# A change to a kernel

A Trainium2 kernel in Tile for eight cores. Each change is traced through the code before it is run; then its result is given, and at the end why.

## The inputs

From the reference program:

~~~python
kernel_name = 'mk_xattn_ffn_d1_seqx_r4_22bbc0'
~~~

The reference program's inputs, by name, type and shape, before any split over the cores:

~~~text
x: bfloat16 [8, 256, 512]
ctx_2048: bfloat16 [8, 256, 512]
L0_xattn_ssm_kernel: bfloat16 [32, 512]
L0_xattn_D: bfloat16 [32]
L0_ffn_sw1: bfloat16 [682, 512]
L0_ffn_sw2: bfloat16 [512, 682]
L0_ffn_sw3: bfloat16 [682, 512]
L0_ffn_ew1: bfloat16 [8, 682, 512]
L0_ffn_ew2: bfloat16 [8, 512, 682]
L0_ffn_ew3: bfloat16 [8, 682, 512]
L0_ffn_wr: bfloat16 [8, 512]
~~~

## The kernel

This version passes the check below.

~~~python
import concourse.bass as bass
from concourse import mybir
from concourse.kernels.custom_comms.operand import DstId, remote_transfer
from concourse.libnrt import PhysicalAddress, get_dma_mask_from_physical
from concourse.masks import make_identity
from concourse.replica_groups import logical_to_physical_core_id
F32 = mybir.dt.float32
BF = mybir.dt.bfloat16
FH = mybir.dt.float16
U32 = mybir.dt.uint32
ACT = mybir.ActivationFunctionType
ALU = mybir.AluOpType
GROUPS = [list(range(8))]
C = 96
NI = C // 16
W = C // 2
HD = 682
HT = [(i * 128, min(128, HD - i * 128)) for i in range(6)]
EPS = 1e-5
def input_shard_spec():
    ax = ("core_a", "core_b", "hbm")
    return {
        "x": (None, ax, None),
        "ctx_2048": (None, ax, None),
        "L0_xattn_ssm_kernel": (ax, None),
        "L0_xattn_D": (ax,),
        "L0_ffn_ew1": (ax, None, None),
        "L0_ffn_ew2": (ax, None, None),
        "L0_ffn_ew3": (ax, None, None),
    }
def shifted(t, lt, h):
    a = t[:]
    return bass.AP(a.tensor, a.offset + lt * 512 + h * 16, [a.ap[0], [1, 8], [64, 8], [1, 8]])
def unshifted(t, lt, h):
    a = t[:]
    return bass.AP(a.tensor, a.offset + lt * 512 + h * 16, [a.ap[0], [0, 8], [64, 8], [1, 8]])
def flip(a, n):
    w = a.ap[-1][1] // n
    return bass.AP(a.tensor, a.offset + w - 1, [a.ap[0], [w, n], [-1, w]] if n > 1 else [a.ap[0], [-1, w]])
def kernel(tc, ins, outs):
    nc = tc.nc
    ET = mybir.EngineType
    with tc.manual_schedule(engines={ET.PE, ET.DVE, ET.Activation, ET.Pool, ET.SP}):
        _body(tc, nc, ins, outs)
def _body(tc, nc, ins, outs):
    x, ctx = ins["x"], ins["ctx_2048"]
    kern, dd, wr = ins["L0_xattn_ssm_kernel"], ins["L0_xattn_D"], ins["L0_ffn_wr"]
    out = outs[0]
    V, A, G, T = nc.vector, nc.scalar, nc.gpsimd, nc.tensor
    with (
        tc.sbuf_pool(name="cst", bufs=1) as cst,
        tc.sbuf_pool(name="big", bufs=1) as big,
        tc.sbuf_pool(name="wrk", bufs=3) as wrk,
        tc.tile_pool(name="dram", bufs=1, space=bass.MemoryType.DRAM) as dram,
        tc.psum_pool(name="ps", bufs=4) as psp,
        tc.psum_pool(name="pa", bufs=1) as pap,
    ):
        def ps(shape, dt_=F32):
            return psp.tile(shape, dt_, name="ps", tag="ps")
        ctx_sb = big.tile([128, 2, 512], BF, name="ctx_sb")
        x_sb = big.tile([128, 2, 512], BF, name="x_sb")
        S = big.tile([128, 4, 512], BF, name="S")
        kd = dram.tile([4, 256], BF, name="kd")
        zz = cst.tile([128, 128], BF, name="zz")
        dbc = cst.tile([128, 4], BF, name="dbc")
        wr_sb = cst.tile([8, 512], BF, name="wr_sb")
        warm = cst.tile([128, 1], F32, name="warm")
        mhalf = cst.tile([128, 2], F32, name="mhalf")
        V.memset(warm[:], 0.0)
        V.memset(zz[:], 0.0)
        V.memset(mhalf[:], -0.5)
        A.activation(warm[:], warm[:], ACT.Silu)
        A.dma_start(out=kd[:, 128:256], in_=kern[:, 0:128])
        nc.sync.dma_start(out=ctx_sb[:], in_=ctx[:, :, :].flatten_outer_dims().rearrange("(t p) l -> p t l", t=2))
        A.dma_start(out=kd[:, 0:128], in_=zz[0:4, :])
        nc.sync.dma_start(out=x_sb[:], in_=x[:, :, :].flatten_outer_dims().rearrange("(t p) l -> p t l", t=2))
        A.dma_start(out=dbc[:], in_=dd[:].unsqueeze(0).to_broadcast([128, 4]))
        ka = kern[:, :]
        kda = kd[:]
        A.dma_start(out=S[:, :, 0:128], in_=bass.AP(kda.tensor, kda.offset + 1, [[1, 128], [256, 4], [1, 128]]))
        A.dma_start(out=S[:, :, 128:512], in_=bass.AP(ka.tensor, ka.offset + 1, [[1, 128], [512, 4], [1, 384]]))
        nc.sync.dma_start(out=wr_sb[:], in_=wr[:, :])
        ident = cst.tile([128, 128], BF, name="ident")
        make_identity(nc, ident[:])
        identh = cst.tile([128, 128], FH, name="identh")
        anti = cst.tile([128, 128], BF, name="anti")
        antid = cst.tile([128, 4, 128], BF, name="antid")
        V.tensor_copy(identh[:], ident[:])
        V.tensor_copy(flip(anti[:], 1), ident[:])
        wT = {}
        for pre in ("s", "e"):
            w1, w3, w2 = ((ins["L0_ffn_sw1"], ins["L0_ffn_sw3"], ins["L0_ffn_sw2"]) if pre == "s"
                          else (ins["L0_ffn_ew1"][0], ins["L0_ffn_ew3"][0], ins["L0_ffn_ew2"][0]))
            t1 = big.tile([128, 4, 640], BF, name="w1" + pre)
            t3 = big.tile([128, 4, 640], BF, name="w3" + pre)
            tc_ = big.tile([128, 4, 128], BF, name="wc" + pre)
            t2 = big.tile([128, 6, 512], BF, name="w2" + pre)
            nc.sync.dma_start_transpose(t1[:], w1[0:640, :])
            nc.sync.dma_start_transpose(t3[:], w3[0:640, :])
            nc.sync.dma_start_transpose(tc_[:, :, 0:64], w1[HD - 64:HD, :])
            nc.sync.dma_start_transpose(tc_[:, :, 64:128], w3[HD - 64:HD, :])
            nc.sync.dma_start_transpose(t2[:, 0:5, :], w2[:, 0:640])
            nc.sync.dma_start_transpose(t2[:, 5, :], w2[:, HD - 128:HD])
            wT[pre] = (t1, t3, tc_, t2)
        kx = big.tile([128, 128, 16], BF, name="kx")
        qx = big.tile([128, 128, 16], FH, name="qx")
        q_sb = big.tile([128, 2, 512], FH, name="q_sb")
        cf = big.tile([128, 2, 512], BF, name="cf")
        KV = big.tile([128, 2, 4, 4, 256], BF, name="KV")
        P = big.tile([128, 2, 4, 8, 4, 4, 8], BF, name="P")
        st = wrk.tile([128, 2, 6], F32, name="st")
        mv = wrk.tile([128, 2, 2], F32, name="mv")
        ve = wrk.tile([128, 2], F32, name="ve")
        rs = wrk.tile([128, 2], F32, name="rs")
        def heat(n):
            w_ = ps([128, 128])
            for _ in range(n):
                T.matmul(w_[:], zz[:], zz[:], start=True, stop=True)
        def kext(t, lt, h, sh):
            a = kx[:]
            return bass.AP(a.tensor, a.offset + lt * 512 + t * 256 + h * 16, [a.ap[0], [sh, 8], [64, 4], [1, 8]])
        def kv(eng, t, mt):
            for h in range(4):
                eng.tensor_tensor(KV[:, t, mt, h, :].rearrange("p (d b j) -> p d b j", d=8, b=4),
                                  kext(t, mt, h, 0), kext(t, mt, h, 1), ALU.mult)
        def q_bn(t):
            V.bn_stats(st[:, t, :], x_sb[:, t, :])
        def q_rs(t):
            V.bn_aggr(mv[:, t, :], st[:, t, :])
            V.tensor_scalar_add(ve[:, t:t + 1], mv[:, t, 1:2], EPS)
            G.tensor_tensor(rs[:, t:t + 1], ve[:, t:t + 1], mhalf[:, 0:1], ALU.pow)
        def q_apply(t):
            V.tensor_scalar(q_sb[:, t, :], x_sb[:, t, :], mv[:, t, 0:1], rs[:, t:t + 1], ALU.subtract, ALU.mult)
        def q_trans(t):
            p = ps([128, 4, 128], FH)
            for lt in range(4):
                T.transpose(p[:, lt, :], q_sb[:, t, lt * 128:(lt + 1) * 128], identh[:])
            qv = qx[:].rearrange("p (a t g) j -> p a t g j", a=4, t=2)
            pv = p[:].rearrange("p a (g j) -> p a g j", j=8)
            for s in (slice(0, 1), slice(1, 4)):
                A.copy(qv[:, s, t, :, 0:8], pv[:, s])
                A.copy(qv[:, s, t, :, 8:15], qv[:, s, t, :, 0:7])
        heat(30)
        for t in range(2):
            V.tensor_copy(flip(cf[:, t, :], 4), ctx_sb[:, t, :].rearrange("p (a l) -> p a l", a=4))
        G.tensor_tensor(antid[:], anti[:].unsqueeze(1).to_broadcast([128, 4, 128]),
                        dbc[:].unsqueeze(2).to_broadcast([128, 4, 128]), ALU.mult)
        pk = [ps([128, 2, 256], BF) for _ in range(2)]
        for lt in range(4):
            for t in range(2):
                T.transpose(pk[lt // 2][:, lt % 2, t * 128:(t + 1) * 128], cf[:, t, lt * 128:(lt + 1) * 128], ident[:])
        heat(14)
        q_bn(0)
        def pkv(lt):
            return pk[lt // 2][:, lt % 2, :].rearrange("p (g j) -> p g j", j=8)
        V.tensor_copy(kx[:, 0:32, 0:8], pkv(0))
        A.copy(kx[:, 0:32, 8:15], kx[:, 0:32, 0:7])
        V.tensor_copy(kx[:, 32:64, 0:8], pkv(1))
        A.copy(kx[:, 32:64, 8:15], kx[:, 32:64, 0:7])
        A.copy(kx[:, 64:128, 0:8], pk[1][:].rearrange("p a (g j) -> p (a g) j", j=8))
        A.copy(kx[:, 64:128, 8:15], kx[:, 64:128, 0:7])
        q_rs(0)
        tri = cst.tile([128, 128], BF, name="tri")
        ones = cst.tile([128, 128], BF, name="ones")
        iota_x = cst.tile([128, C, 8], FH, name="iota_x")
        iota8 = cst.tile([128, 8], F32, name="iota8")
        G.memset(tri[:], 1.0)
        G.affine_select(out=tri[:], in_=tri[:], compare_op=ALU.is_gt, fill=0.0, base=0, pattern=[[1, 128]], channel_multiplier=-1)
        G.memset(ones[:], 1.0)
        G.iota(iota_x[:], pattern=[[1, C], [0, 8]], base=1, channel_multiplier=0, allow_small_or_imprecise_dtypes=True)
        G.iota(iota8[:], pattern=[[1, 8]], base=0, channel_multiplier=0, allow_small_or_imprecise_dtypes=True)
        kv(V, 0, 0)
        V.tensor_add(S[:, :, 0:128], S[:, :, 0:128], antid[:])
        q_apply(0)
        kv(G, 0, 3)
        hs = big.tile([128, 6, 256], BF, name="hs")
        hT = big.tile([128, 6, NI, 8, 16], BF, name="hT")
        accA = [pap.tile([128, 512], F32, name="accA%d" % t, tag="a%d" % t) for t in range(2)]
        accB = [pap.tile([128, 128], F32, name="accB%d" % t) for t in range(2)]
        def conv(t, lt, hp, off=False):
            y = ps([128, 2, 256])
            for k in range(2):
                h = 2 * hp + k
                for mt in range(lt + 1):
                    dl = lt - mt
                    rhs = KV[:, t, mt, h, :]
                    T.matmul(y[:, k, :], S[:, h, dl * 128:dl * 128 + 128], rhs, start=(mt == 0), stop=(mt == lt))
            if off:
                yb = wrk.tile([128, 2, 256], BF, name="yb")
                A.copy(yb[:], y[:])
            for k in range(2):
                h = 2 * hp + k
                qa = qx[:]
                qs = bass.AP(qa.tensor, qa.offset + lt * 512 + t * 256 + h * 16, [qa.ap[0], [1, 8], [64, 4], [1, 8]])
                src_ = (yb if off else y)[:, k, :].rearrange("p (d b j) -> p d b j", d=8, b=4)
                V.tensor_tensor(P[:, t, lt, :, :, h, :], src_, qs, ALU.mult)
        def xadd(t):
            T.matmul(accA[t][:, 0:384], ident[:], x_sb[:, t, 0:384], start=True, stop=False)
            T.matmul(accB[t][:], ident[:], x_sb[:, t, 384:512], start=True, stop=False)
        def dsum(t, lt):
            sl = accA[t][:, lt * 128:(lt + 1) * 128] if lt < 3 else accB[t][:]
            for d in range(8):
                lh = P[:, t, lt, d].rearrange("p b h j -> p (b h j)")
                T.matmul(sl, lh, ident[:], start=False, stop=(d == 7 and lt >= 2))
        st2 = wrk.tile([128, 2, 2, 6], F32, name="st2")
        mv2 = wrk.tile([128, 2, 2], F32, name="mv2")
        ve2 = wrk.tile([128, 2], F32, name="ve2")
        rs2 = wrk.tile([128, 2], F32, name="rs2")
        nm2 = wrk.tile([128, 2], F32, name="nm2")
        xs = big.tile([128, 2, 8, 4, W], FH, name="xs")
        xr = big.tile([128, 2, 8, 4, W], FH, name="xr")
        xn = big.tile([128, 2, 512], FH, name="xn")
        xnT = big.tile([128, 2, 4, 128], FH, name="xnT")
        x1 = big.tile([128, 2, 512], F32, name="x1")
        def ln2_a(t):
            V.bn_stats(st2[:, t, 0, :], accA[t][:, 0:384])
        def ln2_b(t):
            V.bn_stats(st2[:, t, 1, :], accB[t][:])
            V.bn_aggr(mv2[:, t, :], st2[:, t, :, :])
            V.tensor_scalar_add(ve2[:, t:t + 1], mv2[:, t, 1:2], EPS)
            G.tensor_tensor(rs2[:, t:t + 1], ve2[:, t:t + 1], mhalf[:, 0:1], ALU.pow)
        def ln2_c(t):
            V.scalar_tensor_tensor(nm2[:, t:t + 1], mv2[:, t, 0:1], -1.0, rs2[:, t:t + 1], ALU.mult, ALU.mult)
            V.tensor_scalar(xn[:, t, 0:384], accA[t][:, 0:384], mv2[:, t, 0:1], rs2[:, t:t + 1], ALU.subtract, ALU.mult)
            A.activation(xn[:, t, 384:512], accB[t][:], ACT.Identity, bias=nm2[:, t:t + 1], scale=rs2[:, t:t + 1])
        def ln2_t(t):
            p = ps([128, 4, 128], FH)
            for lt in range(4):
                T.transpose(p[:, lt, :], xn[:, t, lt * 128:(lt + 1) * 128], identh[:])
            V.tensor_copy(xnT[:, t], p[:])
        def x1copy(t):
            A.copy(x1[:, t, 0:384], accA[t][:, 0:384])
            A.copy(x1[:, t, 384:512], accB[t][:])
        mx = wrk.tile([128, 2, 8], F32, name="mx")
        mi = wrk.tile([128, 2, 8], U32, name="mi")
        oh = wrk.tile([128, 2, 2, 8], BF, name="oh")
        M = wrk.tile([128, 2, 8], BF, name="M")
        pos = wrk.tile([128, 2, 8], FH, name="pos")
        th = wrk.tile([128, 2, 8], F32, name="th")
        nml = wrk.tile([128, 2], F32, name="nml")
        gates = wrk.tile([128, 2, 8], FH, name="gates")
        oht = big.tile([128, 2, C, 8], FH, name="oht")
        pg = big.tile([128, 2, NI, 8, 16], FH, name="pg")
        PGT = big.tile([128, NI, 256], FH, name="PGT")
        wrT = cst.tile([128, 4, 8], BF, name="wrT")
        def logits(t):
            pl = ps([128, 8])
            for lt in range(4):
                T.matmul(pl[:], xnT[:, t, lt, :], wrT[:, lt, :], start=(lt == 0), stop=(lt == 3))
            V.max(mx[:, t, :], pl[:])
            V.max_index(mi[:, t, :], mx[:, t, :], pl[:])
            V.tensor_tensor(oh[:, t], iota8[:].unsqueeze(1).to_broadcast([128, 2, 8]),
                            mi[:, t, 0:2].unsqueeze(2).to_broadcast([128, 2, 8]), ALU.is_equal)
            V.tensor_add(M[:, t, :], oh[:, t, 0, :], oh[:, t, 1, :])
            return pl
        def gate_th(t, pl):
            V.tensor_add(nml[:, t:t + 1], mx[:, t, 0:1], mx[:, t, 1:2])
            V.tensor_scalar_mul(nml[:, t:t + 1], nml[:, t:t + 1], -0.5)
            A.activation(th[:, t, :], pl[:], ACT.Tanh, bias=nml[:, t:t + 1])
        def gate_g(t):
            V.tensor_scalar(th[:, t, :], th[:, t, :], 0.5, 0.5, ALU.mult, ALU.add)
            V.tensor_mul(gates[:, t, :], th[:, t, :], M[:, t, :])
        def position(t):
            pp = ps([128, 8])
            T.matmul(pp[:], tri[:], M[:, t, :], start=True, stop=(t == 0))
            if t:
                T.matmul(pp[:], ones[:], M[:, 0, :], start=False, stop=True)
            V.scalar_tensor_tensor(pos[:, t, :], pp[:], 1.0, M[:, t, :], ALU.add, ALU.mult)
        def onehot(t, c0, c1):
            V.tensor_tensor(oht[:, t, c0:c1, :], iota_x[:, c0:c1, :],
                            pos[:, t, :].unsqueeze(1).to_broadcast([128, c1 - c0, 8]), ALU.is_equal)
        def pgm(t):
            V.tensor_tensor(pg[:, t].rearrange("p i e c -> p i c e"), oht[:, t].rearrange("p (i c) e -> p i c e", c=16),
                            gates[:, t, :].unsqueeze(1).unsqueeze(1).to_broadcast([128, NI, 16, 8]), ALU.mult)
        def up_s(t, un, pool):
            t1, t3, tc_, _ = wT["s"]
            hts = ((0, 1), (2, 3), (4,))[un]
            n = len(hts) * 128
            pu = ps([128, 2, 128])
            pv = ps([128, 2, 128])
            sl = wrk.tile([128, 2, 128], BF, name="sls")
            vb = wrk.tile([128, 2, 128], BF, name="vb")
            for w_, p_ in ((t1, pu), (t3, pv)):
                for k, ht in enumerate(hts):
                    for dt_ in range(4):
                        T.matmul(p_[:, k, :], w_[:, dt_, ht * 128:(ht + 1) * 128], xnT[:, t, dt_, :], start=(dt_ == 0), stop=(dt_ == 3))
            if un == 2:
                for dt_ in range(4):
                    T.matmul(pv[:, 1, :], tc_[:, dt_, :], xnT[:, t, dt_, :], start=(dt_ == 0), stop=(dt_ == 3))
            k = len(hts)
            ts = slice(t * 128, (t + 1) * 128)
            A.activation(sl[:, 0:k, :], pu[:, 0:k, :], ACT.Silu)
            if un == 2:
                A.activation(sl[64:128, 1, :], pv[0:64, 1, :], ACT.Silu)
            src_ = pv
            if pool:
                A.copy(vb[:, 0:k, :], pv[:, 0:k, :])
                if un == 2:
                    A.copy(vb[64:128, 1, :], pv[64:128, 1, :])
                src_ = vb
            e_ = G if pool else V
            e_.tensor_tensor(hs[:, hts[0]:hts[0] + k, ts], src_[:, 0:k, :], sl[:, 0:k, :], ALU.mult)
            if un == 2:
                e_.tensor_tensor(hs[64:128, 5, ts], src_[64:128, 1, :], sl[64:128, 1, :], ALU.mult)
        pf = {}
        def acc_mm(t, lhsT, rhs, first=False, last=False):
            if t not in pf:
                pf[t] = pap.tile([128, 512], F32, name="pf%d" % t, tag="a%d" % t)
            T.matmul(pf[t][:], lhsT, rhs, start=first, stop=last)
        def down_s(t, h0, h1):
            for ht in range(h0, h1):
                acc_mm(t, hs[:, ht, t * 128:(t + 1) * 128], wT["s"][3][:, ht, :], ht == 0)
        q_trans(0)
        conv(0, 0, 0)
        kv(V, 0, 1)
        conv(0, 0, 1, True)
        xadd(0)
        conv(0, 1, 0)
        kv(V, 0, 2)
        conv(0, 1, 1, True)
        kv(G, 1, 1)
        q_bn(1)
        conv(0, 2, 0)
        dsum(0, 0)
        q_rs(1)
        conv(0, 2, 1, True)
        dsum(0, 1)
        q_apply(1)
        kv(V, 1, 0)
        conv(0, 3, 0)
        q_trans(1)
        dsum(0, 2)
        xadd(1)
        conv(0, 3, 1, True)
        kv(G, 1, 2)
        ln2_a(0)
        conv(1, 0, 0, True)
        conv(1, 0, 1, True)
        dsum(0, 3)
        kv(G, 1, 3)
        conv(1, 1, 0, True)
        ln2_b(0)
        conv(1, 1, 1, True)
        dsum(1, 0)
        p = ps([128, 4, 8], BF)
        for lt in range(4):
            T.transpose(p[:, lt, :], wr_sb[:, lt * 128:(lt + 1) * 128], ident[0:8, 0:8])
        A.copy(wrT[:], p[:])
        ln2_c(0)
        conv(1, 2, 0, True)
        conv(1, 2, 1, True)
        ln2_t(0)
        x1copy(0)
        dsum(1, 1)
        conv(1, 3, 0, True)
        pl0 = logits(0)
        dsum(1, 2)
        G.memset(hs[0:64, 5, :], 0.0)
        G.memset(hT[0:64, 5, :, :, :], 0.0)
        for pre in ("s", "e"):
            G.memset(wT[pre][3][0:128 - (HD - 640), 5, :], 0.0)
        conv(1, 3, 1, True)
        ln2_a(1)
        gate_th(0, pl0)
        position(0)
        up_s(0, 0, True)
        dsum(1, 3)
        ln2_b(1)
        onehot(0, 0, C)
        up_s(0, 1, True)
        ln2_c(1)
        up_s(0, 2, True)
        ln2_t(1)
        x1copy(1)
        down_s(0, 0, 2)
        pl1 = logits(1)
        down_s(0, 2, 4)
        position(1)
        onehot(1, 0, W)
        down_s(0, 4, 6)
        onehot(1, W, C)
        gate_g(0)
        gate_th(1, pl1)
        with tc.collective(replica_groups=GROUPS, shared_outs=[xr[:]], sems=2) as cc:
            for hf in range(2):
                for dt_ in range(4):
                    p = ps([128, 8, W])
                    for t in range(2):
                        rhs = oht[:, t, hf * W:(hf + 1) * W, :].rearrange("p c e -> p e c")
                        T.matmul(p[:], xn[:, t, dt_ * 128:(dt_ + 1) * 128], rhs, start=(t == 0), stop=(t == 1))
                    (A.copy if dt_ % 2 else V.tensor_copy)(xs[:, hf, :, dt_, :], p[:])
                inc = cc.remote_dma_broadcast_einops(
                    xr[:, hf].rearrange("p s a c -> p s (a c)"), xs[:, hf].rearrange("p s a c -> p s (a c)"),
                    remote_sem=cc.sems[hf], rearrange="R p S f -> S p R f")
                cc.wait_inc(cc.sems[hf], inc, acquire=[xr[:, hf]])
        for un in range(3):
            up_s(1, un, False)
        gate_g(1)
        pgm(0)
        pgm(1)
        ys = big.tile([128, NI, 512], BF, name="ys")
        yr = big.tile([128, NI, 512], BF, name="yr")
        fin = big.tile([128, 2, 512], BF, name="fin")
        allf = big.tile([128, 8, 2, 512], BF, name="allf")
        G.memset(allf[:], 0.0)
        def up_e(gq, ht):
            t1, t3, tc_, _ = wT["e"]
            n = 8 * W
            rhs = [xr[:, gq, :, dt_, :] for dt_ in range(4)]
            cs = slice(ht * 128, (ht + 1) * 128)
            sl = wrk.tile([128, 512], BF, name="sl")
            pu = ps([128, 512])
            p0, pv = 0, pu
            if ht < 5:
                for dt_ in range(4):
                    T.matmul(pu[:, 0:n], t1[:, dt_, cs], rhs[dt_], start=(dt_ == 0), stop=(dt_ == 3))
                pv = ps([128, 512])
                for dt_ in range(4):
                    T.matmul(pv[:, 0:n], t3[:, dt_, cs], rhs[dt_], start=(dt_ == 0), stop=(dt_ == 3))
                A.activation(sl[:, 0:n], pu[:, 0:n], ACT.Silu)
            else:
                p0 = 64
                for dt_ in range(4):
                    T.matmul(pu[:, 0:n], tc_[:, dt_, :], rhs[dt_], start=(dt_ == 0), stop=(dt_ == 3))
                A.activation(sl[64:128, 0:n], pu[0:64, 0:n], ACT.Silu)
            V.tensor_tensor(
                hT[p0:128, ht, gq * 3:(gq + 1) * 3, :, :].rearrange("p i s c -> p s i c"),
                pv[p0:128, 0:n].rearrange("p (s i c) -> p s i c", c=16, s=8),
                sl[p0:128, 0:n].rearrange("p (s i c) -> p s i c", c=16, s=8), ALU.mult)
        def down_e(i, split=False):
            py = ps([128, 512])
            for ht in range(6):
                T.matmul(py[:], hT[:, ht, i, :, :].rearrange("p s c -> p (s c)"), wT["e"][3][:, ht, :], start=(ht == 0), stop=(ht == 5))
            (A.copy if i % 2 else V.tensor_copy)(ys[:, i, :], py[:])
        def pgt(i0):
            p = ps([128, 3, 256], FH)
            for i in range(i0, i0 + 3):
                for t in range(2):
                    T.transpose(p[:, i - i0, t * 128:(t + 1) * 128], pg[:, t, i].rearrange("p e c -> p (e c)"), identh[:])
            A.copy(PGT[:, i0:i0 + 3, :], p[:])
        order = (5, 0, 1, 2, 3, 4)
        with tc.collective(replica_groups=GROUPS, shared_outs=[yr[:], allf[:]], sems=7) as cc:
            def send_y(k, i0, i1):
                isl = slice(i0, i1)
                inc = cc.remote_dma_broadcast_einops(
                    yr[:, isl, :].rearrange("p i d -> p (i d)"), ys[:, isl, :].rearrange("p i d -> p (i d)"),
                    remote_sem=cc.sems[k], rearrange="R (S a) f -> S (R a) f", sizes={"a": 16})
                cc.wait_inc(cc.sems[k], inc, acquire=[yr[:, isl, :]])
            for ht in order:
                up_e(0, ht)
            up_e(1, 5)
            pgt(0)
            pgt(3)
            for i in range(3):
                down_e(i)
            send_y(0, 0, 3)
            for ht in order[1:]:
                up_e(1, ht)
            down_s(1, 0, 6)
            down_e(3)
            down_e(4)
            send_y(1, 3, 5)
            down_e(5)
            send_y(2, 5, 6)
            for i in range(5):
                for t in range(2):
                    acc_mm(t, PGT[:, i, t * 128:(t + 1) * 128], yr[:, i, :])
            for t in range(2):
                acc_mm(t, PGT[:, 5, t * 128:(t + 1) * 128], yr[:, 5, :], last=True)
                V.tensor_add(fin[:, t, :], pf[t][:], x1[:, t, :])
            for arm in tc.SwitchCoreId([mybir.EngineType.Pool]):
                rank = arm.logical % 8
                src = logical_to_physical_core_id(arm.logical, arm.node_id_4)
                dst = logical_to_physical_core_id(arm.logical - rank, arm.node_id_4)
                pa = PhysicalAddress.from_phys(dst, node_id=arm.node_id_4)
                mask = get_dma_mask_from_physical(src, dst)
                eng = [e for e in range(16) if mask >> e & 1]
                per = len(eng) // 2
                q0 = (rank % 4) * 32
                for pc in range(4):
                    tr = []
                    for k in range(2):
                        b = 2 * pc + k
                        m = sum(1 << e for e in eng[k * per:(k + 1) * per])
                        tr.append(remote_transfer(
                            dst_ids=[DstId(rid=pa.rid, pnc=pa.pnc)], dma_engine_mask=m,
                            remote_sem=cc.sems[3 + pc].sem, src=fin[b % 4 * 32:(b % 4 + 1) * 32, pc // 2, :],
                            dst=allf[q0:q0 + 32, b, rank // 4, :]))
                    cc.remote_dma_fused(tr)
                if rank == 0:
                    for pc in range(4):
                        tot = 0
                        for r in range(8):
                            mk = get_dma_mask_from_physical(logical_to_physical_core_id(arm.logical + r, arm.node_id_4), dst)
                            tot += (bin(mk).count("1") // 2) * 2
                        cc.wait_inc(cc.sems[3 + pc], tot, acquire=[allf[:, 2 * pc:2 * pc + 2, :, :]])
        for pc in range(4):
            (nc.sync if pc % 2 else A).dma_start(
                out=out[2 * pc:2 * pc + 2].rearrange("b (c p) l -> p b c l", p=128),
                in_=allf[:, 2 * pc:2 * pc + 2, :, :])
~~~

## The check

Each version is built for the chip and then run in the instruction-level simulator with its race detector on. The run must end, and the outputs must be finite and agree with the reference within bounds. A version can fail by a data race, a semaphore race, a deadlock, NaN or inf, wrong values, a read of memory that it has not written, or a refusal by the build. The simulator fills memory that was never written with NaN and refuses most reads of bytes that still belong to an earlier tile. Tile gives a tile its slot at its first write; tiles of one tag take their slots in the order in which the code first writes them, while other ready work may be reordered; a deadlock over slots is found when the kernel is built.

## Change 1, to the kernel above

~~~diff
--- before.py
+++ after.py
@@ -72,13 +72,13 @@
         A.activation(warm[:], warm[:], ACT.Silu)
         A.dma_start(out=kd[:, 128:256], in_=kern[:, 0:128])
         nc.sync.dma_start(out=ctx_sb[:], in_=ctx[:, :, :].flatten_outer_dims().rearrange("(t p) l -> p t l", t=2))
-        A.dma_start(out=kd[:, 0:128], in_=zz[0:4, :])
+        nc.sync.dma_start(out=kd[:, 0:128], in_=zz[0:4, :])
+        A.dma_start(out=dbc[:], in_=dd[:].unsqueeze(0).to_broadcast([128, 4]))
         nc.sync.dma_start(out=x_sb[:], in_=x[:, :, :].flatten_outer_dims().rearrange("(t p) l -> p t l", t=2))
-        A.dma_start(out=dbc[:], in_=dd[:].unsqueeze(0).to_broadcast([128, 4]))
         ka = kern[:, :]
         kda = kd[:]
-        A.dma_start(out=S[:, :, 0:128], in_=bass.AP(kda.tensor, kda.offset + 1, [[1, 128], [256, 4], [1, 128]]))
-        A.dma_start(out=S[:, :, 128:512], in_=bass.AP(ka.tensor, ka.offset + 1, [[1, 128], [512, 4], [1, 384]]))
+        nc.sync.dma_start(out=S[:, :, 0:128], in_=bass.AP(kda.tensor, kda.offset + 1, [[1, 128], [256, 4], [1, 128]]))
+        nc.sync.dma_start(out=S[:, :, 128:512], in_=bass.AP(ka.tensor, ka.offset + 1, [[1, 128], [512, 4], [1, 384]]))
         nc.sync.dma_start(out=wr_sb[:], in_=wr[:, :])
         ident = cst.tile([128, 128], BF, name="ident")
         make_identity(nc, ident[:])
@@ -143,13 +143,22 @@
         heat(30)
         for t in range(2):
             V.tensor_copy(flip(cf[:, t, :], 4), ctx_sb[:, t, :].rearrange("p (a l) -> p a l", a=4))
+        tri = cst.tile([128, 128], BF, name="tri")
+        ones = cst.tile([128, 128], BF, name="ones")
+        iota_x = cst.tile([128, C, 8], FH, name="iota_x")
+        iota8 = cst.tile([128, 8], F32, name="iota8")
+        G.memset(tri[:], 1.0)
+        G.affine_select(out=tri[:], in_=tri[:], compare_op=ALU.is_gt, fill=0.0, base=0, pattern=[[1, 128]], channel_multiplier=-1)
+        G.memset(ones[:], 1.0)
+        G.iota(iota_x[:], pattern=[[1, C], [0, 8]], base=1, channel_multiplier=0, allow_small_or_imprecise_dtypes=True)
+        G.iota(iota8[:], pattern=[[1, 8]], base=0, channel_multiplier=0, allow_small_or_imprecise_dtypes=True)
         G.tensor_tensor(antid[:], anti[:].unsqueeze(1).to_broadcast([128, 4, 128]),
                         dbc[:].unsqueeze(2).to_broadcast([128, 4, 128]), ALU.mult)
         pk = [ps([128, 2, 256], BF) for _ in range(2)]
         for lt in range(4):
             for t in range(2):
                 T.transpose(pk[lt // 2][:, lt % 2, t * 128:(t + 1) * 128], cf[:, t, lt * 128:(lt + 1) * 128], ident[:])
-        heat(14)
+        heat(26)
         q_bn(0)
         def pkv(lt):
             return pk[lt // 2][:, lt % 2, :].rearrange("p (g j) -> p g j", j=8)
@@ -160,18 +169,10 @@
         A.copy(kx[:, 64:128, 0:8], pk[1][:].rearrange("p a (g j) -> p (a g) j", j=8))
         A.copy(kx[:, 64:128, 8:15], kx[:, 64:128, 0:7])
         q_rs(0)
-        tri = cst.tile([128, 128], BF, name="tri")
-        ones = cst.tile([128, 128], BF, name="ones")
-        iota_x = cst.tile([128, C, 8], FH, name="iota_x")
-        iota8 = cst.tile([128, 8], F32, name="iota8")
-        G.memset(tri[:], 1.0)
-        G.affine_select(out=tri[:], in_=tri[:], compare_op=ALU.is_gt, fill=0.0, base=0, pattern=[[1, 128]], channel_multiplier=-1)
-        G.memset(ones[:], 1.0)
-        G.iota(iota_x[:], pattern=[[1, C], [0, 8]], base=1, channel_multiplier=0, allow_small_or_imprecise_dtypes=True)
-        G.iota(iota8[:], pattern=[[1, 8]], base=0, channel_multiplier=0, allow_small_or_imprecise_dtypes=True)
         kv(V, 0, 0)
         V.tensor_add(S[:, :, 0:128], S[:, :, 0:128], antid[:])
         q_apply(0)
+        kv(G, 0, 2)
         kv(G, 0, 3)
         hs = big.tile([128, 6, 256], BF, name="hs")
         hT = big.tile([128, 6, NI, 8, 16], BF, name="hT")
@@ -310,24 +311,23 @@
         def down_s(t, h0, h1):
             for ht in range(h0, h1):
                 acc_mm(t, hs[:, ht, t * 128:(t + 1) * 128], wT["s"][3][:, ht, :], ht == 0)
+        conv(0, 0, 0, True)
+        conv(0, 0, 1, True)
         q_trans(0)
-        conv(0, 0, 0)
+        xadd(0)
         kv(V, 0, 1)
-        conv(0, 0, 1, True)
-        xadd(0)
-        conv(0, 1, 0)
-        kv(V, 0, 2)
+        conv(0, 1, 0, True)
+        q_bn(1)
         conv(0, 1, 1, True)
+        dsum(0, 0)
         kv(G, 1, 1)
-        q_bn(1)
-        conv(0, 2, 0)
-        dsum(0, 0)
+        conv(0, 2, 0, True)
         q_rs(1)
         conv(0, 2, 1, True)
         dsum(0, 1)
+        kv(V, 1, 0)
+        conv(0, 3, 0, True)
         q_apply(1)
-        kv(V, 1, 0)
-        conv(0, 3, 0)
         q_trans(1)
         dsum(0, 2)
         xadd(1)
~~~

### Trace

1. Hunks in order.
   - Hunk 1: the zero fill of `kd[:, 0:128]` moves from the Activation queue to SP. The `dbc` load stays on Activation but is issued earlier. Both `S` loads move to SP.
   - Hunk 2: `tri`, `ones`, `iota_x` and `iota8` (pool `cst`) and their five Pool instructions move ahead of the `antid` product. `heat(14)` becomes `heat(26)`, on one tile of tag `ps`.
   - Hunk 3: the old place of those constants goes, and `kv(G, 0, 2)` is added before `kv(G, 0, 3)`.
   - Hunk 4: `conv(0, 0, 0, True)` and `conv(0, 0, 1, True)` now precede `q_trans(0)`. All convs with t=0 take `off=True`, so each uses a `yb` tile (pool `wrk`, 3 slots). `kv(V, 0, 2)` goes. `q_bn(1)`, `kv(G, 1, 1)`, `kv(V, 1, 0)` and `q_apply(1)` shift.

2. Hunk 1: can an `S` load read `kd` too early?
   - Columns 128:256 are written by `A.dma_start(out=kd[:, 128:256], ...)`. Columns 0:128 are written by `nc.sync.dma_start(out=kd[:, 0:128], in_=zz[0:4, :])`.
   - The load pattern `[[1, 128], [256, 4], [1, 128]]` at offset 1 reaches 1+127+127 = 255 within a row of 256, so it stays inside row h.
   - Two DMAs on one queue are not ordered by the queue; the DMA page of the Trainium skill says a dependent DMA needs the first one's completion semaphore. `kd` is a tile, both writes precede the read in the code, and the dependency tracking inserts that wait.
   - The Activation queue ahead of the kern copy holds only `warm`, which waits on a Vector memset, so SP cannot be caught in a cycle. `zz` is written by `V.memset(zz[:], 0.0)` above. This closes.

3. `dbc` issued earlier: it reads the input `dd` and writes a fresh tile. Its reader is the Pool product into `antid`, further down. Nothing else touches it.

4. Hunk 2: does Pool block on anything new?
   - The constants need no input from another engine. `affine_select` reads `tri` after `G.memset(tri[:], 1.0)`.
   - `antid` then waits for `anti` (Vector) and `dbc` (Activation DMA), both earlier in the code.
   - First readers are `position` (`tri`, `ones`), `logits` (`iota8`) and `onehot` (`iota_x`), all much later. All four names are still defined before use.

5. `heat(26)`: each matmul is `start=True, stop=True` from `zz` into one `ps` tile, and nobody reads it. Only the count changes.

6. Hunk 3: `kv(G, 0, 2)` writes `KV[:, 0, 2, h, :]`.
   - `kext(0, 2, h, sh)` starts at element 1024 + h*16, which is group 64 + h, with group steps of 4.
   - Those groups are filled by `A.copy(kx[:, 64:128, 0:8], ...)` and `A.copy(kx[:, 64:128, 8:15], ...)` above. The highest offset within a group is 7+7 = 14, inside 0:15.
   - All operands are SBUF, which Pool may read.
   - The first reader is `conv(0, 2, 0, True)`, later in the code. The removed `kv(V, 0, 2)` wrote the same bytes, so nothing is left unwritten.

7. Hunk 4, slots of `ps`.
   - Writes in order: heat tile, `pk[0]`, `pk[1]`, second heat tile, then y of `conv(0,0,0)`, y of `conv(0,0,1)`, and p of `q_trans(0)`.
   - The readers of `pk[0]` are the Vector copies of `pkv(0)` and `pkv(1)`. The reader of `pk[1]` is the Activation copy from it. All of these are earlier on their engines, so there is no slot cycle.

8. Hunk 4, the first conv by hand: t=0, lt=0, hp=0, off=True.
   - PE: for k=0,1 one matmul each, from `S[:, h, 0:128]` and `KV[:, 0, 0, h, :]`. Both are written: `V.tensor_add(S[:, :, 0:128], ...)` and `kv(V, 0, 0)` come earlier.
   - Activation: `A.copy(yb[:], y[:])`.
   - Vector: `V.tensor_tensor(P[:, t, lt, :, :, h, :], src_, qs, ALU.mult)`. Here `qs` is built on `qx` at offset 0*512 + 0*256 + h*16 with `[1, 8], [64, 4], [1, 8]`. For h=0 that is groups 0, 4, 8, 12, elements 0 to 14.

9. Who writes those bytes of `qx` before this read?
   - `qx = big.tile([128, 128, 16], FH, name="qx")` only declares the tile. The only writers are in `q_trans`: `A.copy(qv[:, s, t, :, 0:8], pv[:, s])` and `A.copy(qv[:, s, t, :, 8:15], qv[:, s, t, :, 0:7])`.
   - The first call of `q_trans` is `q_trans(0)`, now two lines after `conv(0, 0, 0, True)`. `q_apply(0)` writes `q_sb`, not `qx`.
   - So the read comes before any write of the tile.

10. Could a dependency still make Vector wait for the later copies?
    - Dependencies are recorded per instruction as the code is traced, from accesses already made. At the Vector product `qx` has no earlier writer, so there is no read-after-write edge.
    - When `q_trans(0)` is traced, its Activation copies into the same groups become later writers and get a write-after-read edge: they wait for the Vector product, not the reverse.
    - `tc.manual_schedule` names DVE, Activation and PE, and each of them keeps its own code order; across the two engines it is the write-after-read edge by which nothing moves the product after the copies.

11. Extent: two convs, h = 0 to 3, all of `P[:, 0, 0]`. `dsum(0, 0)` would carry it through `accA[0]` to layer norm and the output. The third conv, `conv(0, 1, 0, True)`, follows `q_trans(0)` and reads groups 32 and up, which that call fills.

12. Remaining moves.
    - `q_apply(1)` still follows `q_rs(1)` and precedes `q_trans(1)`. `kv(V, 1, 0)` precedes `conv(1, 0, 0, True)`.
    - `dsum(0, 0)` follows `xadd(0)`, which opens `accA[0]` and `accB[0]`.
    - `yb` with 3 slots is freed by Vector products that each follow their copy. None of these fails by itself.

13. Weighing. The other hunks only reorder issue and keep each writer ahead of its reader. The product in `conv(0, 0, 0, True)` reads `qx` with no write behind it on any schedule, and it is reached early. The bytes are unwritten, so the forecast is a read of never-written memory.

Verdict before the run: it reads memory that it has not written, or goes out of bounds (chance of passing: 3 in 100).

### Result

The version read memory that it had not written, or went out of bounds.

~~~text
concourse.bass_interp.WorkerFailure: Worker process crashed during simulation: 1 (exit code 1), 2 (exit code 1), 3 (exit code 1), 4 (exit code 1), 5 (exit code 1), 6 (exit code 1), 7 (exit code 1), 8 (exit code 1)
Worker 1 raised RuntimeError: Attempt to read data for sbuf tensor qx_165 (id: 27) accessed memory that's uninitialized
(The other workers' errors are in this exception's `raised`, and on stderr.)
~~~

## Trying a fix

Steps 8 to 10 found this fault: `qx_165` in the message is the tile `qx`, which the product of `conv(0, 0, 0, True)` reads before `q_trans(0)` writes it. The repair must put those copies ahead of the Vector products of both early convs.

~~~diff
--- before.py
+++ after.py
@@ -312,7 +312,7 @@
             for ht in range(h0, h1):
                 acc_mm(t, hs[:, ht, t * 128:(t + 1) * 128], wT["s"][3][:, ht, :], ht == 0)
+        q_trans(0)
         conv(0, 0, 0, True)
         conv(0, 0, 1, True)
-        q_trans(0)
         xadd(0)
         kv(V, 0, 1)
~~~

With `q_trans(0)` first, its copies fill elements 0 to 14 of every t=0 group before any product reads `qx`, and the wait now runs the right way. Under the tag `ps`, p and the two y tiles take slots that come free, and the readers of `pk[0]` and `pk[1]` come earlier on their engines. The remaining risk is a second fault in the moved DMAs or the added `yb` tiles, which looks small. Chance of passing: 93 in 100.

The patched version passed the check.

The pass bears out the cause: with `q_trans(0)` first, the four products of the two convs read written bytes. The patch cures the fault. It gives up the place of the two convs ahead of `q_trans(0)`, and keeps the rest of change 1. The Vector products in `conv`, its only reads of `qx`, were the other place to mend. No hunk was tested alone, and the patched version was not run on a chip.

## Why change 1 failed

The rule that decides the case: for most reads of a tile, a write of the bytes read must precede the read in program order. A later write may only wait for the read, so no wait can lead from that write back to the read. The rule comes from the code's data flow and the message. Before the change, the call `q_trans(0)` above `conv(0, 0, 0)` protected these products.

By the code a chip would go wrong too: the copies may only follow the products, so heads 0 to 3 of the first block would be multiplied by bytes that this kernel had not written (not run).

The trace in hindsight. The forecast was right, and steps 9 and 10 decided it. Step 13 is too broad where it says that the other hunks only reorder issue: hunk 1 moves three DMAs to another queue, hunk 2 turns `heat(14)` into `heat(26)`, and hunk 3 adds `kv(G, 0, 2)` on Pool; none of these bears on the fault. The order of first writes in step 7 recounts correctly for the failing version; in the patched version p comes before the two y tiles. The start element in step 6, 2*512 = 1024, group 64, also holds. Steps 2 and 10 rest on the described dependency tracking and on the manual schedule keeping code order, whose source is not printed. The patched version keeps the moved DMAs, the moved constants and `kv(G, 0, 2)`, and it passed with them together, which settles the doubts of steps 2, 4 and 6 for the check. The trace named no second fault, and the run showed none.

To carry over. When calls to helper functions are reordered, list every tile that the helper reads through its closure, here `qx` through `qs`, and find the calls that write the bytes it reads. A tile declared above a read is not a tile written above it.
